# Six transformer layers with windowed attention, token shift and gated feed-forward

A Trainium2 kernel in raw Bass, and a series of changes to it. Each change is traced through the code, then its result is given.

The residual stream `X` stays in SBUF as eight batches of 512 tokens, and `all_layers` runs 51 iterations of eight steps over it, one batch of one layer per iteration. Each engine runs its own `cycle(n, p)`; attention stages of a `Pair` (a group of four heads on two token tiles) follow each other by the fixed lags `LAG_T` to `LAG_Y`, and the feed-forward of batch `n - 2`, up to its `down`, runs beside them. For that feed-forward the sync queue loads the shifted rows into `f_sh`, VectorE computes statistics and normalises into `f_xn`, TensorE transposes the result into `p_ta`, and ScalarE and VectorE split it into `f_xh` and `f_xl`. The two PSUM banks `p_ta` and `p_tb` are shared by all transposes and by the feed-forward products. Inside `all_layers` only counting semaphores order the engines, and each wait names the count that the producer or the last reader must have reached.

## The inputs

The reference program's inputs, by name, type and shape:

~~~text
L0_attn_x: float32 [8, 512, 128]
L0_attn_P_q: float32 [16, 128, 64]
L0_attn_P_k: float32 [16, 128, 64]
L0_attn_P_v: float32 [16, 128, 64]
L0_attn_P_o: float32 [16, 128, 64]
L0_ffn_Wqkv: float32 [6, 128, 3072]
L0_ffn_q_scale: float32 [6, 64]
L0_ffn_k_scale: float32 [6, 64]
L0_ffn_Wo: float32 [6, 1024, 128]
L0_ffn_ln_g: float32 [6, 128]
L0_ffn_ln_b: float32 [6, 128]
L0_ffn_W1: float32 [6, 128, 682]
L0_ffn_b1: float32 [6, 682]
L0_ffn_W2: float32 [6, 341, 128]
L0_ffn_b2: float32 [6, 128]
~~~

## The kernel

This version passes the check below. Parts that the changes do not touch are left out, as marked.

~~~python
from contextlib import ExitStack
import numpy as np
import concourse.bass as bass
from concourse import mybir
F32 = mybir.dt.float32
F32R = mybir.dt.float32r
BF16 = mybir.dt.bfloat16
ALU = mybir.AluOpType
ACT = mybir.ActivationFunctionType
AX = mybir.AxisListType
NB = 8
T = 512
D = 128
P = 128
MT = T // P
H = 16
DH = 64
DEPTH = 6
NI = DEPTH * NB
WIN = 32
G = 4
HG = H // G
CQ = HG * DH
WP = T // (2 * WIN)
KW = 3 * WIN
XC = WIN + T
DI = int(D * 4 * 2 / 3)
FCH = [(o, min(P, DI - o)) for o in range(0, DI, P)]
NF = len(FCH)
STEPS = H
NEG = -1e30
LN_EPS = 1e-5
def ge(engine, sem, count):
    if isinstance(count, int) and count <= 0:
        return
    engine.wait_ge(sem, count)
# ... lines 37 to 45 left out
def at(b, j, lag, batches=NB):
    c = j - lag
    if not 0 <= b * STEPS + c < batches * STEPS:
        return None
    return At(b, c)
def every_step(engine, step, drain):
    for b in range(NB):
        for j in range(STEPS):
            step(b, j, b % 2)
    for j in range(drain):
        step(NB, j, 0)
def shifted_loads(sp, x_sh, X, batch, done):
    src, dst = tokens(X, batch).rearrange("p (m d) -> p m d", d=D), x_sh.rearrange("p (m d) -> p m d", d=D)
    half = D // 2
    sp.dma_start(dst[:, :, 0:half], src[:, :, 0:half]).then_inc(done, 16)
    sp.dma_start(dst[1:P, :, half:D], src[0:P - 1, :, half:D]).then_inc(done, 16)
    sp.dma_start(dst[0:1, 1:MT, half:D], src[P - 1:P, 0:MT - 1, half:D]).then_inc(done, 16)
def tokens(X, batch):
    return X[:, batch * T:(batch + 1) * T]
F_X, F_LOGITS, F_DIAGONAL = 8, 2, 4
F_O, F_T, F_Z, F_V = 4, 5, 7, 13
F_BANKS = 5
F_TILES = ((0, 3), (1, 2))
def first_attention(nc, dram, X, ident, banks, w, A, S, X0, kept):
    with ExitStack() as ctx:
        sb = lambda name, shape, dt=F32: ctx.enter_context(nc.sbuf_tensor("f_" + name, shape, dt))
        sem = lambda name: ctx.enter_context(nc.semaphore("f_" + name))
# ... lines 73 to 78 left out
        QK = sb("QK", [P, 3, 2, T])
        E = sb("E", [P, 2, 4, T])
# ... lines 81 to 86 left out
        V = sb("V", [P, MT, H * DH])
        O = sb("O", [P, 2, T])
        OT = sb("OT", [P, 8, MT, P])
# ... lines 90 to 108 left out
        def tiles(s):
            for n in range(4):
                yield n, F_TILES[s.pos % 2][n // 2], 4 * s.k + n
# ... lines 112 to 119 left out
        with nc.Block() as block:
            @block.sync
            def _(sp):
# ... lines 123 to 137 left out
                for b in range(NB):
                    sp.wait_ge(x_out, b + 1)
                    sp.dma_start(tokens(X0, b), tokens(X, b)).then_inc(kept, 16)
                    if b == 0:
# ... lines 142 to 224 left out
                def high_w(n):
                    part, c = halves[n]
                    if n % 2 == 0:
                        act.wait_ge(w_loaded[part], 16)
                    act.activation(wh[part][:, c], pw[part][:, c], ACT.Copy).then_inc(w_hi, 1)
                def high_x(b):
                    act.wait_ge(xt_loaded[b % 2], 16 * (b // 2 + 1))
                    ge(act, v_ready, (b - 1) * 8)
                    act.activation(xh[:, b % 2, :], xt_sb[:, b % 2, :], ACT.Copy).then_inc(xh_ready, 1)
# ... lines 234 to 241 left out
                    def projected():
                        if a:
                            pair, part = (a.k // 2) % 3, a.pos % 2
                            act.wait_ge(y_ready, a.k + 1)
                            ge(act, logits_ready, 2 * (a.k - part - 4))
                            act.activation(QK[:, pair, part, :], p_y[:, :], ACT.Copy, scale=1.0 if part else 8.0).then_inc(y_out, 1)
# ... lines 248 to 260 left out
                    def values():
                        if r and r.pos < 8:
                            i, half = divmod(r.pos, 2)
                            act.wait_ge(v_ready, r.batch * 8 + r.pos + 1)
                            ge(act, o_ready, (r.batch - 1) * 8 + r.pos + 1)
                            act.activation(V[:, i, half * T:half * T + T], p_vt[:, :], ACT.Copy).then_inc(v_out, 1)
# ... lines 267 to 287 left out
            def _(pool):
# ... lines 289 to 291 left out
                def step(b, j, odd):
# ... lines 293 to 303 left out
                    def power(batch):
                        pool.wait_ge(var_ready, batch + 1)
                        pool.tensor_tensor(rstd[:, :], ve[:, :], mhalf[:, :], ALU.pow).then_inc(rstd_ready, 1)
                    if last and j == F_Z + 2:
                        power(last.batch)
# ... lines 309 to 312 left out
            def _(dve):
                def low_w(n):
                    part, c = halves[n]
                    dve.wait_ge(w_hi, (0, 2, 1, 3, 4, 5).index(n) + 1)
                    dve.tensor_tensor(wl[part][:, c], pw[part][:, c], wh[part][:, c].bitcast(F32), ALU.subtract).then_inc(w_lo, 1)
                def low_x(b):
                    dve.wait_ge(xh_ready, b + 1)
                    dve.tensor_tensor(xl[:, b % 2, :], xt_sb[:, b % 2, :], xh[:, b % 2, :].bitcast(F32), ALU.subtract).then_inc(xl_ready, 1)
# ... lines 321 to 326 left out
                def step(b, j, odd):
# ... lines 328 to 340 left out
                    def diagonals(turn):
                        if g:
                            for n, i, tile in tiles(g):
                                if n // 2 == turn:
# ... lines 345 to 348 left out
                                    ins = dve.scalar_tensor_tensor(diag_only[:, n, :], E[:, g.par, n, i * P:(i + 1) * P], 1.0,
                                                                   ident[:, :], ALU.mult, ALU.mult,
                                                                   accum_out=ediag[:, g.par, n:n + 1])
                            ins.then_inc(diag_ready, 1)
# ... lines 353 to 366 left out
                    def add(batch):
                        dve.wait_ge(z_ready, (batch + 1) * 16)
                        ge(dve, x_out, batch)
                        if batch == 0:
                            dve.wait_ge(x_loaded, 16)
                        dve.tensor_tensor(xn[:, :], tokens(X, batch), p_z[:, :], ALU.add).then_inc(sum_ready, 1)
                    def stats(batch):
                        dve.wait_ge(sum_ready, batch + 1)
                        statistics(dve, xn, st, ag, ve, stats_ready, aggr_ready, var_ready, batch)
                    def norms():
                        if last and j == F_Z:
# ... lines 378 to 380 left out
                        if last and j == F_Z + 3:
                            normalise(dve, xn, ag, rstd, rstd_ready, tokens(X, last.batch), x_out, last.batch)
                        if b == NB and j == STEPS - 1:
                            add(NB - 1)
                            stats(NB - 1)
                            normalise(dve, xn, ag, rstd, rstd_ready, tokens(X, NB - 1), x_out, NB - 1)
                    diagonals(0)
                    diagonals(1)
# ... lines 389 to 401 left out
                    if b == 7 and j == 1:
                        dve.tensor_copy(A["masks"][:, :, :], masks_f[:, :, 0:2 * KW])
                        dve.tensor_copy(A["ident_b"][:, :], ident[:, :])
                every_step(dve, step, STEPS)
def statistics(dve, x, st, ag, ve, stats_ready, aggr_ready, var_ready, n):
    for i in range(MT):
        ins = dve.bn_stats(st[:, i, :], x[:, i * D:(i + 1) * D])
    ins.then_inc(stats_ready, 1)
    dve.wait_ge(stats_ready, n + 1)
    dve.memset(ve[:, :], 0.0)
    for i in range(MT):
        ins = dve.bn_aggr(ag[:, i, :], st[:, i, :])
    ins.then_inc(aggr_ready, 1)
    dve.wait_ge(aggr_ready, n + 1)
    dve.tensor_scalar(ve[:, :], ag[:, :, 1], LN_EPS, None, ALU.add).then_inc(var_ready, 1)
def normalise(dve, x, ag, rstd, rstd_ready, out, done, n):
    dve.wait_ge(rstd_ready, n + 1)
    for i in range(MT):
        ins = dve.tensor_scalar(out[:, i * D:(i + 1) * D], x[:, i * D:(i + 1) * D], ag[:, i, 0:1], rstd[:, i:i + 1],
                                ALU.subtract, ALU.mult)
    ins.then_inc(done, 1)
class Weights:
    def __init__(self, nc, ctx):
        sb = lambda name, shape: ctx.enter_context(nc.sbuf_tensor(name, shape, F32))
        self.scales = sb("w_scales", [P, 2, DH])
        self.out = sb("w_out", [P, 8, D])
        self.w1 = sb("w_w1", [P, 2 * DI])
        self.w2 = sb("w_w2", [P, 2, NF, D])
        self.cols = sb("w_cols", [P, 2 + 2 * NF])
    def up_loads(self, dram, layer):
        return ((self.w1[:, :], dram["w1"][layer]), (self.cols[:, :], dram["cols"][layer]))
    def down_load(self, dram, layer):
        return self.w2[:, layer % 2, :, :], dram["w2"][layer]
NP = STEPS // 2
LAG_T, LAG_S, LAG_PT, LAG_O, LAG_Y = 2, 4, 6, 7, 7
P_BIAS, P_NORM, P_TURN, P_GATE, P_GATES, P_GELU, P_VALUES, P_X = 1, 1, 2, 3, 4, 5, 6, 7
class Pair:
    def __init__(self, k):
        self.k, self.pos, self.batch = k, k % NP, k // NP
        self.g, self.half = self.pos // 2, self.pos % 2
        self.group = self.batch * G + self.g
        self.par, self.gpar = k % 2, self.g % 2
        self.layer, self.first = self.batch // NB, self.batch % NB == 0
def pair_at(n, p, lag):
    k = n * NP + p - lag
    return Pair(k) if 0 <= k < NI * NP else None
def prepared(n):
    if n == 0:
        return 0
    return n // NB + 1 if n % NB == 4 and n // NB + 1 < DEPTH else None
def layer_constants(nc, ctx):
    made = {}
    def sb(name, shape, dt=F32):
        made[name] = ctx.enter_context(nc.sbuf_tensor("a_" + name, shape, dt))
# ... lines 456 to 463 left out
def layer_buffers(nc, ctx, made):
    def sb(name, shape, dt=F32):
        made[name] = ctx.enter_context(nc.sbuf_tensor("a_" + name, shape, dt))
# ... lines 467 to 471 left out
    sb("sq", [P, 4 * CQ])
    for n in ("ssq", "ssqc", "rn"):
        sb(n, [P, 2, 4 * HG])
    for n in ("u", "r"):
        sb(n, [P, 2, 4 * CQ])
    sb("v", [P, 4 * CQ])
    sb("QK", [P, 2, 4, XC])
    for n in ("V_even", "V_odd"):
        sb(n, [P, G, MT, CQ])
    sb("E", [P, 2, 8, KW])
    sb("PN", [P, 2, 4, 2 * P])
    for n in ("negmax", "esum", "erec"):
        sb(n, [P, 2, 8])
    sb("PT", [P, 2, 8, P])
    sb("OT", [P, 2, 2, CQ])
    for n in ("w1h", "w1l"):
        sb(n, [P, 2, 2 * DI], F32R)
    sb("bias", [P, 2, 2 * NF])
    for n in ("f_sh", "f_xn"):
        sb(n, [P, T])
    sb("st", [P, MT, 6])
    sb("ag", [P, MT, 2])
    for n in ("ve", "rstd"):
        sb(n, [P, MT])
    for n in ("f_xh", "f_xl"):
        sb(n, [P, T], F32R)
    for n in ("gate", "h"):
        sb(n, [P, NF, T])
def layer_pads(nc, ctx, A):
    sem = lambda name: ctx.enter_context(nc.semaphore("c_" + name))
    zeroed, made = sem("zeroed"), sem("made")
    with nc.Block() as block:
        @block.gpsimd
        def _(pool):
            pool.memset(A["minus_half"][:, :], -0.5).then_inc(zeroed, 1)
            pool.memset(A["QK"][:, :, :, 0:WIN], 0.0).then_inc(zeroed, 1)
            pool.memset(A["PN"][:, :, :, :], 0.0).then_inc(zeroed, 1)
            pool.memset(A["h"][:, NF - 1, :], 1.0).then_inc(zeroed, 1)
            pool.wait_ge(zeroed, 4)
        @block.vector
        def _(dve):
            dve.memset(A["V_even"][0:WIN, :, 0, :], 0.0).then_inc(made, 1)
            dve.memset(A["f_sh"][0:1, D // 2:D], 0.0).then_inc(made, 1)
            dve.memset(A["gate"][:, NF - 1, :], 0.0).then_inc(made, 1)
            dve.wait_ge(made, 3)
def high_weights(act, A, raw, g):
    return act.activation(A["wh"][:, g, :], raw, ACT.Copy)
def low_weights(dve, A, raw, g):
    return dve.tensor_tensor(A["wl"][:, g, :], raw, A["wh"][:, g, :].bitcast(F32), ALU.subtract)
def rotation(dve, A, w, m):
    swap = lambda x: x.rearrange("p s (h f) -> p s h f", h=2)
    dve.tensor_tensor(A["rot_c"][:, m, :, :], A["tabs_c"][:, m, :, :], w.scales[:, :, :], ALU.mult)
    return dve.tensor_tensor(swap(A["rot_s"][:, m, :, :]), swap(A["tabs_s"][:, m, :, :]), swap(w.scales[:, :, :])[:, :, ::-1, :],
                             ALU.mult)
def all_layers(nc, X, ident, psum, banks, A, w, dram, S, kept):
    raw, wh, wl, rot_c, rot_s, masks, ident_b, minus_half = (
        A[n] for n in ("raw", "wh", "wl", "rot_c", "rot_s", "masks", "ident_b", "minus_half"))
    x_sh, xh, xl, sq, ssq, ssqc, rn, u, v, r = (
        A[n] for n in ("x_sh", "xh", "xl", "sq", "ssq", "ssqc", "rn", "u", "v", "r"))
    QK, V_even, V_odd, E, PN, negmax, esum, erec, PT, OT = (
        A[n] for n in ("QK", "V_even", "V_odd", "E", "PN", "negmax", "esum", "erec", "PT", "OT"))
    w1h, w1l, bias, f_sh, f_xn, f_xh, f_xl, gate, h = (
        A[n] for n in ("w1h", "w1l", "bias", "f_sh", "f_xn", "f_xh", "f_xl", "gate", "h"))
    st, ag, ve, rstd = (A[n] for n in ("st", "ag", "ve", "rstd"))
    p_qk, p_vo, p_ta, p_tb, p_y = banks[0:2], banks[2], banks[5], banks[6], banks[7]
    p_t = (p_ta, p_tb)
    p_s = psum[:, 3:5, 0:4 * KW]
    def every_iteration(engine, cycle):
        for n in range(NI + 3):
            for p in range(NP):
                cycle(n, p)
    def done(n, p, lag):
        return max(0, min(n * NP + p - lag + 1, NI * NP))
    def split_at(n, p):
        g = p // 2 - 1 if n % NB == NB - 1 and p in (2, 4, 6) else G - 1 if n % NB == 0 and n and p == 0 else None
        if g is None:
            return None
        last = n if g < G - 1 else n - 1
        layer = last // NB + 1
        return (layer, g, last * NP + 2 * g + 2) if layer < DEPTH else None
    up_column = lambda c, part: slice(DI * (1 - part) + FCH[c][0], DI * (1 - part) + FCH[c][0] + FCH[c][1])
    with nc.Block() as block:
        @block.sync
        def _(sp):
            moved = {}
            def move_values(a):
                name = f"v_moved{a.half}_{a.layer}"
                m = 2 * a.half
                sp.wait_ge(S["v_out"], a.k + 1)
                ge(sp, S[name], moved.get(name, 0))
                sp.dma_start(V_even[WIN:KW, a.g, m:m + 2, :], V_odd[0:64, a.g, m:m + 2, :]).then_inc(S[name], 16)
                later = slice(m + 1, min(m + 3, MT))
                sp.dma_start(V_even[0:WIN, a.g, later, :], V_odd[KW:P, a.g, later.start - 1:later.stop - 1, :]).then_inc(S[name], 16)
                moved[name] = moved.get(name, 0) + 32
            def load_raw(layer, g):
                sp.wait_ge(S["w_lo"], G * layer + max(0, g - 1))
                ge(sp, S[f"raw{g % 2}"], 16 * (2 * (layer - 1) + g // 2))
                sp.dma_start(raw[:, g % 2, :], dram["qkv"][layer][:, g, :]).then_inc(S[f"raw{g % 2}"], 16)
            def cycle(n, p):
                a = pair_at(n, p, 0)
                if a:
                    move_values(a)
                f = n - 2
                if p == 0 and 0 <= f < NI:
                    sp.wait_ge(S["x_out"], f + 1)
                    ge(sp, S["normed"], f)
                    shifted_loads(sp, f_sh, X, f % NB, S["f_loaded"])
                if p == 1 and 1 <= n < NI - 1:
                    sp.wait_ge(S["xt"], n + 1)
                    ge(sp, S["f_out"], n + 2 - NB)
                    shifted_loads(sp, x_sh, X, (n + 1) % NB, S["x_loaded"])
                l, i = n // NB + 1, n % NB
                if l < DEPTH:
                    if (i, p) == (1, 2):
                        load_raw(l, 0)
                        load_raw(l, 1)
                        ge(sp, S["rot"], MT * (l - 1))
                        sp.dma_start(w.scales[:, :, :], dram["scales"][l].partition_broadcast(P)).then_inc(S["scales"], 16)
                    if (i, p) in ((NB - 1, 3), (NB - 1, 5)):
                        load_raw(l, (p + 1) // 2)
                    if (i, p) == (2, 3):
                        sp.wait_ge(S["biased"], 2 * l)
                        sp.wait_ge(S["w1_lo"], l)
                        for dst, src in w.up_loads(dram, l):
                            sp.dma_start(dst, src).then_inc(S["w1"], 16)
                    if (i, p) == (3, 3):
                        ge(sp, S["down"], (l - 1) * NB)
                        dst, src = w.down_load(dram, l)
                        sp.dma_start(dst, src).then_inc(S["w2"], 16)
                for g in range(G):
                    back = n * NP + p - (2 * g + 2 + LAG_Y)
                    layer = back // (NB * NP) + 1
                    if back >= 0 and back % (NB * NP) == (NB - 1) * NP and layer < DEPTH:
                        sp.wait_ge(S["y"], back + 2 * g + 2)
                        ge(sp, S["wo"], 16 * (G * (layer - 1) + g))
                        sp.dma_start(w.out[:, 2 * g:2 * g + 2, :], dram["wo"][layer][:, 2 * g:2 * g + 2, :]).then_inc(S["wo"], 16)
            sp.wait_ge(S["xt"], 1)
            shifted_loads(sp, x_sh, X, 1, S["x_loaded"])
            every_iteration(sp, cycle)
            for name, count in moved.items():
                sp.wait_ge(S[name], count)
            sp.wait_ge(S["x_loaded"], 48 * NI)
            sp.wait_ge(S["f_loaded"], 48 * NI)
            sp.wait_ge(S["wo"], 16 * G * (DEPTH - 1))
            for name in ("raw0", "raw1", "w1"):
                sp.wait_ge(S[name], 32 * (DEPTH - 1))
            for name in ("scales", "w2"):
                sp.wait_ge(S[name], 16 * (DEPTH - 1))
        @block.tensor
        def _(pe):
            def transpose_x(n):
                pe.wait_ge(S["x_loaded"], 48 * (n + 1))
                ge(pe, S["xl"], n)
                ge(pe, S["h"], NF * (n - 3) + 1)
                ge(pe, S["pt_out1"], done(n - 1, P_X, LAG_PT))
                for i in range(MT):
                    ins = pe.transpose(p_tb[:, i * P:(i + 1) * P], x_sh[:, i * P:(i + 1) * P], ident[:, :])
                ins.then_inc(S["xt"], 1)
            def turn(n):
                f = n - 2
                if 0 <= f < NI:
                    pe.wait_ge(S["normed"], f + 1)
                    ge(pe, S["h"], NF * f)
                    pe.wait_ge(S["qk_out0"], done(n, P_TURN, LAG_T))
                    for i in range(MT):
                        ins = pe.transpose(p_ta[:, i * P:(i + 1) * P], f_xn[:, i * P:(i + 1) * P], ident[:, :])
                    ins.then_inc(S["turned"], 1)
            def up(n, p, c, part, bank):
                f = n - 2
                if 0 <= f < NI:
                    l = f // NB
                    if bank is p_ta:
                        pe.wait_ge(S["qk_out0"], done(n, p, LAG_T))
                    else:
                        pe.wait_ge(S["pt_out1"], done(n, p, LAG_PT))
                    if part == 0:
                        if f % NB == 0 and c == 0:
                            pe.wait_ge(S["w1_lo"], l + 1)
                        pe.wait_ge(S["f_xl"], f + 1)
                        ge(pe, S["xl"], min(n, NI))
                        ge(pe, S["gate"], NF * f + c)
                    else:
                        pe.wait_ge(S["gate"], NF * (f + 1))
                        ge(pe, S["f_out"], f)
                        ge(pe, S["h"], NF * f + c)
                    col, rows = up_column(c, part), FCH[c][1]
                    pe.matmul(bank[0:rows, :], w1h[:, l % 2, col], f_xh[:, :], start=True, stop=False)
                    pe.matmul(bank[0:rows, :], w1l[:, l % 2, col], f_xh[:, :], start=False, stop=False)
                    pe.matmul(bank[0:rows, :], w1h[:, l % 2, col], f_xl[:, :], start=False, stop=True).then_inc(S["up"], 1)
            def down(n):
                f = n - 3
                if 0 <= f < NI:
                    l = f // NB
                    if f % NB == 0:
                        ge(pe, S["w2"], 16 * l)
                    pe.wait_ge(S["h"], NF * (f + 1))
                    pe.wait_ge(S["qk_out1"], done(n, P_GELU, LAG_T))
                    ge(pe, S["gate"], NF * min(f + 2, NI))
                    for c in range(NF):
                        rows = FCH[c][1] + (c == NF - 1)
# ... lines 672 to 711 left out
            def transpose_qk(n, p, mm):
                t = pair_at(n, p, LAG_T)
                if t:
# ... lines 715 to 719 left out
                    if mm == 1:
                        if p in (P_GATE, P_GATES):
                            ge(pe, S["gate"], NF * f + 1 + (p == P_GATES) if f >= 0 else 0)
                        if p == P_VALUES:
                            ge(pe, S["h"], NF * f + 1 if f >= 0 else 0)
                        if p == P_X and n + 1 < NI:
                            pe.wait_ge(S["xl"], n + 2)
                        if p == P_BIAS and prepared(n) is not None:
                            pe.wait_ge(S["biased"], 2 * prepared(n) + 2)
                    for c in range(4):
                        ins = pe.transpose(p_t[mm][:, c * P:(c + 1) * P], r[:, t.par, mm * 512 + c * P:mm * 512 + (c + 1) * P], ident[:, :])
                    ins.then_inc(S[f"qkt{mm}"], 1)
            def transpose_probs(n, p, hp):
                t = pair_at(n, p, LAG_PT)
                if t:
                    f = n - 2
                    pe.wait_ge(S[f"pn{hp}"], t.k + 1)
                    pe.wait_ge(S[f"qk_out{hp}"], done(n, p - hp, LAG_T))
                    if n == NI:
                        pe.wait_ge(S[f"pt_out{hp}"], t.k)
                        if hp == 1 and p > P_GATE:
                            pe.wait_ge(S["gate"], NF * f + p - P_GATE)
                    if hp == 0:
                        if p == P_TURN:
                            ge(pe, S["f_xl"], f + 1)
                        if p == P_GATES:
                            ge(pe, S["gate"], NF * (f + 1))
                        if p == P_VALUES:
                            ge(pe, S["h"], NF * f + 2 if f >= 0 else 0)
                        if p == P_X:
                            ge(pe, S["h"], NF * (f + 1))
                    if hp == 1 and p == P_GELU + 1:
                        ge(pe, S["f_out"], f)
                    for i in range(4):
                        first = KW if i % 2 else 0
                        ins = pe.transpose(p_t[hp][:, i * P:(i + 1) * P], PN[:, t.par, 2 * hp + i // 2, first:first + P], ident[:, :])
                    ins.then_inc(S[f"pt{hp}"], 1)
            def outputs(n, p):
                a, o = pair_at(n, p, 0), pair_at(n, p, LAG_O)
                if o:
# ... lines 760 to 763 left out
                    if o.half:
                        pe.wait_ge(S[f"v_moved0_{o.layer}"], (group + 1) * 32)
                    pe.wait_ge(S["v_out"], a.k if a else NI * NP)
                    ge(pe, S["o_out"], o.k)
                    for hp in range(2):
                        for i in range(4):
                            keys = slice(0, P if i % 2 else KW)
                            V = (V_odd if i % 2 else V_even)[keys, o.g, 2 * o.half + i // 2, :]
# ... lines 772 to 799 left out
            def output_projection(n, p):
                y = pair_at(n, p, LAG_Y)
                if y:
                    pe.wait_ge(S["o_out"], y.k + 1)
                    if y.pos == 0:
                        ge(pe, S["x_out"], y.batch)
                    if y.first and y.half == 0:
                        ge(pe, S["wo"], 16 * (G * (y.layer - 1) + y.g + 1))
# ... lines 808 to 814 left out
            def cycle(n, p):
                project(n, p, 0)
                transpose_probs(n, p, 1)
                outputs(n, p)
                logits(n, p)
                transpose_qk(n, p, 0)
                if p == P_BIAS:
                    shifts(n)
                if p == P_GATE:
                    up(n, p, 0, 0, p_tb)
                if p == P_X and n + 1 < NI:
                    transpose_x(n + 1)
                project(n, p, 1)
                if p == P_TURN:
                    turn(n)
                if p == P_GATES:
                    up(n, p, 1, 0, p_tb)
                if p == P_VALUES:
                    up(n, p, 0, 1, p_tb)
                if p == P_X:
                    up(n, p, 2, 1, p_ta)
                values(n, p)
                if p == P_GATES:
                    up(n, p, 2, 0, p_ta)
                if p == P_VALUES:
                    up(n, p, 1, 1, p_ta)
                transpose_qk(n, p, 1)
                output_projection(n, p)
                transpose_probs(n, p, 0)
                if p == P_GELU:
                    down(n)
# ... lines 846 to 848 left out
        def _(act):
            def high_x(n):
                act.wait_ge(S["xt"], n + 1)
                ge(act, S["v"], (n - 1) * NP)
                act.activation(xh[:, n % 2, :], p_tb[:, :], ACT.Copy).then_inc(S["xh"], 1)
            def turned(n):
                f = n - 2
                if 0 <= f < NI:
                    act.wait_ge(S["turned"], f + 1)
                    ge(act, S["up"], 2 * NF * f)
                    act.activation(f_xh[:, :], p_ta[:, :], ACT.Copy).then_inc(S["f_xh"], 1)
            def gate_out(n, c, bank):
                f = n - 2
                if 0 <= f < NI:
                    rows = FCH[c][1]
                    act.wait_ge(S["up"], 2 * NF * f + c + 1)
                    ge(act, S["h"], NF * (f - 1) + c + 1)
                    if c == 0 and f % NB == 0:
                        act.wait_ge(S["biased"], 2 * (f // NB + 1))
                    act.activation(gate[0:rows, c, :], bank[0:rows, :], ACT.Identity,
                                   bias=bias[0:rows, f // NB % 2, 2 * c:2 * c + 1]).then_inc(S["gate"], 1)
            def gelu(n):
                f = n - 2
                if 0 <= f < NI:
                    act.wait_ge(S["gate"], NF * (f + 1))
                    act.activation(gate[:, :, :], gate[:, :, :], ACT.Gelu).then_inc(S["gelu"], 1)
            def split_up(n):
                l = prepared(n)
                if l is not None:
                    ge(act, S["w1"], 32 * l)
                    ge(act, S["up"], 2 * NF * NB * (l - 1))
                    act.activation(w1h[:, l % 2, :], w.w1[:, :], ACT.Copy, scale=w.cols[:, 0:1]).then_inc(S["w1_hi"], 1)
            def split_qkv(n, p):
                split = split_at(n, p)
                if split:
                    layer, g, count = split
                    act.wait_ge(S["v"], count)
                    act.wait_ge(S[f"raw{g % 2}"], 16 * (2 * (layer - 1) + g // 2 + 1))
                    high_weights(act, A, raw[:, g % 2, :], g).then_inc(S["w_hi"], 1)
            def probs(n, p, hp):
                t = pair_at(n, p, LAG_PT)
                if t:
                    act.wait_ge(S[f"pt{hp}"], t.k + 1)
                    ge(act, S["o"], t.k - 1)
                    act.activation(PT[:, t.par, 4 * hp:4 * hp + 4, :], p_t[hp].rearrange("p (n q) -> p n q", n=4),
                                   ACT.Copy).then_inc(S[f"pt_out{hp}"], 1)
            def outputs(n, p):
                o = pair_at(n, p, LAG_O)
                if o:
                    act.wait_ge(S["o"], o.k + 1)
                    ge(act, S["y"], o.k - 1)
                    act.activation(OT[:, o.par, :, :], p_vo.rearrange("p (e t) -> p e t", e=2),
                                   ACT.Copy).then_inc(S["o_out"], 1)
            def squares(n, p, mm):
                a = pair_at(n, p, 0)
                if a:
                    act.wait_ge(S["qk"], 2 * a.k + mm + 1)
                    ge(act, S["summed"], a.k)
                    act.activation(sq[:, mm * 512:(mm + 1) * 512], p_qk[mm][:, :], ACT.Square).then_inc(S[f"sq{mm}"], 1)
# ... lines 908 to 922 left out
            def exps(n, p, hp, turn):
                s = pair_at(n, p, LAG_S)
                if s:
                    act.wait_ge(S["max"], s.k + 1)
                    ge(act, S[f"pn{hp}"], s.k - 1)
                    for i in (2 * turn, 2 * turn + 1):
                        k, col = 4 * hp + i, (2 * hp + i // 2) * KW
                        ins = act.activation(E[:, s.par, k, :], p_s[:, i % 2, col:col + KW], ACT.Exp,
                                             bias=negmax[:, s.par, k:k + 1], accum_out=esum[:, s.par, k:k + 1])
                    if turn:
                        ins.then_inc(S[f"exp{hp}"], 1)
            def cycle(n, p):
                probs(n, p, 1)
                outputs(n, p)
                squares(n, p, 0)
                queries_and_keys(n, p, 0)
                if p == P_GATE:
                    gate_out(n, 0, p_tb)
                if p == P_X and n + 1 < NI:
                    high_x(n + 1)
                squares(n, p, 1)
                if p == P_TURN:
                    turned(n)
                if p == P_GATES:
                    gate_out(n, 1, p_tb)
                exps(n, p, 0, 0)
                exps(n, p, 0, 1)
                if p == P_GATES:
                    gate_out(n, 2, p_ta)
                queries_and_keys(n, p, 1)
                values(n, p)
                probs(n, p, 0)
                exps(n, p, 1, 0)
                exps(n, p, 1, 1)
                if p == P_GELU:
                    gelu(n)
                if p == 0:
                    split_up(n)
                split_qkv(n, p)
# ... lines 962 to 965 left out
        def _(pool):
            def power(n, p):
                a = pair_at(n, p, 0)
                if a:
                    pool.wait_ge(S["red"], a.k + 1)
                    ge(pool, S["r0"], a.k - 1)
                    pool.tensor_tensor(rn[:, a.par, :], ssqc[:, a.par, :], minus_half[:, :], ALU.pow).then_inc(S["rn"], 1)
# ... lines 973 to 994 left out
            def cycle(n, p):
                power(n, p)
                probs(n, p, 0)
                probs(n, p, 1)
                units(n, p, 1)
                units(n, p, 0)
                f = n - 2
                if p == 0 and 0 <= f < NI:
                    pool.wait_ge(S["var"], f + 1)
                    pool.tensor_tensor(rstd[:, :], ve[:, :], minus_half[:, 0:MT], ALU.pow).then_inc(S["rstd"], 1)
            every_iteration(pool, cycle)
        @block.vector
        def _(dve):
            def low_x(n):
                dve.wait_ge(S["xh"], n + 1)
                dve.tensor_tensor(xl[:, n % 2, :], p_tb[:, :], xh[:, n % 2, :].bitcast(F32), ALU.subtract).then_inc(S["xl"], 1)
            def turned(n):
                f = n - 2
                if 0 <= f < NI:
                    dve.wait_ge(S["f_xh"], f + 1)
                    ge(dve, S["up"], 2 * NF * f)
                    dve.tensor_tensor(f_xl[:, :], p_ta[:, :], f_xh[:, :].bitcast(F32), ALU.subtract).then_inc(S["f_xl"], 1)
            def product(n, c, bank):
                f = n - 2
                if 0 <= f < NI:
                    rows = FCH[c][1]
                    dve.wait_ge(S["up"], 2 * NF * f + NF + c + 1)
                    dve.wait_ge(S["gelu"], f + 1)
                    ge(dve, S["down"], f)
                    dve.scalar_tensor_tensor(h[0:rows, c, :], bank[0:rows, :], bias[0:rows, f // NB % 2, 2 * c + 1:2 * c + 2],
                                             gate[0:rows, c, :], ALU.add, ALU.mult).then_inc(S["h"], 1)
            def feed_forward_out(n):
                f = n - 3
                if 0 <= f < NI:
                    dve.wait_ge(S["down"], f + 1)
                    out = tokens(X, f % NB)
                    dve.tensor_tensor(out, out, p_tb[:, :], ALU.add).then_inc(S["f_out"], 1)
            def stats(n):
                f = n - 2
                if 0 <= f < NI:
                    dve.wait_ge(S["f_loaded"], 48 * (f + 1))
                    statistics(dve, f_sh, st, ag, ve, S["stats"], S["aggr"], S["var"], f)
            def norm(n):
                f = n - 2
                if 0 <= f < NI:
                    ge(dve, S["turned"], f)
                    normalise(dve, f_sh, ag, rstd, S["rstd"], f_xn[:, :], S["normed"], f)
            def split_up(n):
                l = prepared(n)
                if l is not None:
                    dve.wait_ge(S["w1_hi"], l + 1)
                    dve.scalar_tensor_tensor(w1l[:, l % 2, :], w.w1[:, :], w.cols[:, 0:1], w1h[:, l % 2, :].bitcast(F32), ALU.mult,
                                             ALU.subtract).then_inc(S["w1_lo"], 1)
            def biases(n):
                l = prepared(n)
                if l is not None:
                    dve.wait_ge(S["shift"], l + 1)
                    for rows, cols in ((P, slice(0, 2 * NF - 2)), (FCH[-1][1], slice(2 * NF - 2, 2 * NF))):
                        dve.tensor_tensor(bias[0:rows, l % 2, cols], w.cols[0:rows, 2 + cols.start:2 + cols.stop], p_tb[0:rows, cols],
                                          ALU.add).then_inc(S["biased"], 1)
            def split_qkv(n, p):
                split = split_at(n, p)
                if split:
                    layer, g, count = split
                    dve.wait_ge(S["w_hi"], G * layer + g + 1)
                    low_weights(dve, A, raw[:, g % 2, :], g).then_inc(S["w_lo"], 1)
# ... lines 1061 to 1106 left out
            def clamp(n, p):
                a = pair_at(n, p, 0)
                if a:
                    dve.wait_ge(S["summed"], a.k + 1)
                    ge(dve, S["rn"], a.k - 1)
                    dve.tensor_scalar(ssqc[:, a.par, :], ssq[:, a.par, :], 1e-24, None, ALU.max).then_inc(S["red"], 1)
# ... lines 1113 to 1119 left out
            def residual(n):
                b = n - 1
                if 0 <= b < NI:
                    dve.wait_ge(S["y"], (b + 1) * NP)
                    if b == 0:
                        dve.wait_ge(kept, 16 * NB)
                    out = tokens(X, b % NB)
                    dve.tensor_tensor(out, out, p_y[:, :], ALU.add).then_inc(S["x_out"], 1)
            def cycle(n, p):
                if p == P_X:
                    residual(n)
                maxima(n, p)
                if p == P_VALUES:
                    product(n, 0, p_tb)
                if p == P_X and n + 1 < NI:
                    low_x(n + 1)
                cosines(n, p, 0)
                if p == P_TURN:
                    turned(n)
                if p == P_VALUES:
                    product(n, 1, p_ta)
                if p == P_X:
                    product(n, 2, p_ta)
                sines(n, p, 0)
                norms(n, p)
                if p == P_BIAS:
                    split_up(n)
                    biases(n)
                cosines(n, p, 1)
                clamp(n, p)
                sines(n, p, 1)
                if p == P_NORM:
                    norm(n)
                reciprocals(n, p, 0)
                if p == 0:
                    stats(n)
                if p == P_GELU:
                    feed_forward_out(n)
                reciprocals(n, p, 1)
                add(n, p)
                split_qkv(n, p)
            low_x(0)
            every_iteration(dve, cycle)
LAYER_SEMS = ("xt xh xl x_loaded f_loaded qk_out0 qk_out1 pt0 pt1 pt_out0 pt_out1 v_out o_out o y pn0 pn1 exp0 exp1 logits r0 r1 "
              "qkt0 qkt1 sq0 sq1 qk v max red u u_rot rec0 rec1 rn v_rot0 v_rot1 summed x_out weights w_hi w_lo raw0 raw1 scales "
              "wo w1 w2 w1_hi w1_lo shift biased rot normed turned f_xh f_xl up gate gelu h down f_out var rstd stats "
              "aggr").split() + [f"v_moved{i}_{layer}" for i in range(2) for layer in range(DEPTH)]
def semaphores(nc, ctx, prefix, names):
    return {n: ctx.enter_context(nc.semaphore(prefix + n)) for n in names}
def last_norm(nc, X, X0, out):
    with ExitStack() as ctx:
        sb = lambda name, shape: ctx.enter_context(nc.sbuf_tensor("n_" + name, shape, F32))
        sem = lambda name: ctx.enter_context(nc.semaphore("n_" + name))
        y, x0 = sb("y", [P, NB, T]), sb("x0", [P, NB, T])
        x0_loaded, sum_ready = sem("x0_loaded"), sem("sum_ready")
        st, ag = sb("st", [P, NB, MT, 6]), sb("ag", [P, NB, MT, 2])
        ve, rstd, minus_half = sb("ve", [P, NB, MT]), sb("rstd", [P, NB, MT]), sb("minus_half", [P, MT])
        stats_ready, aggr_ready, var_ready, rstd_ready, y_ready, half_set, stored = (
            sem(n) for n in ("stats_ready", "aggr_ready", "var_ready", "rstd_ready", "y_ready", "half_set", "stored"))
        with nc.Block() as block:
# ... lines 1180 to 1191 left out
            def _(pool):
                pool.memset(minus_half[:, :], -0.5).then_inc(half_set, 1)
                pool.wait_ge(half_set, 1)
                for b in range(NB):
                    pool.wait_ge(var_ready, b + 1)
                    pool.tensor_tensor(rstd[:, b, :], ve[:, b, :], minus_half[:, :], ALU.pow).then_inc(rstd_ready, 1)
            @block.sync
            def _(sp):
                sp.dma_start(x0[:, :, :], X0.rearrange("p (b t) -> p b t", b=NB)).then_inc(x0_loaded, 16)
                for b in range(NB):
                    sp.wait_ge(y_ready, b + 1)
                    sp.dma_start(out[:, b * MT:(b + 1) * MT, :], y[:, b, :].rearrange("p (n d) -> p n d", d=D)).then_inc(stored, 16)
                sp.wait_ge(stored, 16 * NB)
def build(nc, dram, out):
    with ExitStack() as ctx:
        X = ctx.enter_context(nc.sbuf_tensor("X", [P, NB * T], F32))
        ident = ctx.enter_context(nc.sbuf_tensor("ident", [P, P], F32))
        psum = ctx.enter_context(nc.psum_tensor("bank", [P, 8, 512], F32))
        banks = [psum[:, i, :] for i in range(8)]
        X0 = nc.dram_tensor("x0_kept", (P, NB * T), F32).ap()
        ident_loaded = ctx.enter_context(nc.semaphore("ident_loaded"))
        with nc.Block() as block:
            @block.sync
            def _(sp):
                sp.dma_start(ident[:, :], dram["ident"]).then_inc(ident_loaded, 16)
                sp.wait_ge(ident_loaded, 16)
        with ExitStack() as inner:
            w = Weights(nc, inner)
            A = layer_constants(nc, inner)
            S = semaphores(nc, inner, "a_", LAYER_SEMS)
            kept = inner.enter_context(nc.semaphore("kept"))
# ... lines 1223 to 1251 left out
def kernel(**inputs):
# ... lines 1253 to 1279 left out
    dram = {n[3:]: nc.dram_tensor(n, a.shape, F32, kind="ExternalInput").ap() for n, a in arrays.items()}
    out = nc.dram_tensor("out", (P, NB * MT, D), F32, kind="ExternalOutput").ap()
# ... lines 1282 to 1286 left out
~~~

## The check

Each version is built for the chip and then run in the instruction-level simulator with its race detector on. The run must end, and the outputs must be finite and agree with the reference within bounds. A version can fail by a data race (a PSUM bank conflict among them), a semaphore race, a deadlock, NaN or inf, wrong values, a read of memory that it has not written, or a refusal by the build. The simulator fills memory that was never written with NaN and refuses most reads of bytes that still belong to an earlier tile.

## Change 1, to the kernel above

~~~diff
--- before.py
+++ after.py
@@ -487,8 +487,7 @@
     for n in ("w1h", "w1l"):
         sb(n, [P, 2, 2 * DI], F32R)
     sb("bias", [P, 2, 2 * NF])
-    for n in ("f_sh", "f_xn"):
-        sb(n, [P, T])
+    sb("f_sh", [P, T])
     sb("st", [P, MT, 6])
     sb("ag", [P, MT, 2])
     for n in ("ve", "rstd"):
@@ -530,8 +529,8 @@
         A[n] for n in ("x_sh", "xh", "xl", "sq", "ssq", "ssqc", "rn", "u", "v", "r"))
     QK, V_even, V_odd, E, PN, negmax, esum, erec, PT, OT = (
         A[n] for n in ("QK", "V_even", "V_odd", "E", "PN", "negmax", "esum", "erec", "PT", "OT"))
-    w1h, w1l, bias, f_sh, f_xn, f_xh, f_xl, gate, h = (
-        A[n] for n in ("w1h", "w1l", "bias", "f_sh", "f_xn", "f_xh", "f_xl", "gate", "h"))
+    w1h, w1l, bias, f_sh, f_xh, f_xl, gate, h = (
+        A[n] for n in ("w1h", "w1l", "bias", "f_sh", "f_xh", "f_xl", "gate", "h"))
     st, ag, ve, rstd = (A[n] for n in ("st", "ag", "ve", "rstd"))
     p_qk, p_vo, p_ta, p_tb, p_y = banks[0:2], banks[2], banks[5], banks[6], banks[7]
     p_t = (p_ta, p_tb)
@@ -574,7 +573,7 @@
                 f = n - 2
                 if p == 0 and 0 <= f < NI:
                     sp.wait_ge(S["x_out"], f + 1)
-                    ge(sp, S["normed"], f)
+                    ge(sp, S["turned"], f)
                     shifted_loads(sp, f_sh, X, f % NB, S["f_loaded"])
                 if p == 1 and 1 <= n < NI - 1:
                     sp.wait_ge(S["xt"], n + 1)
@@ -634,7 +633,7 @@
                     ge(pe, S["h"], NF * f)
                     pe.wait_ge(S["qk_out0"], done(n, P_TURN, LAG_T))
                     for i in range(MT):
-                        ins = pe.transpose(p_ta[:, i * P:(i + 1) * P], f_xn[:, i * P:(i + 1) * P], ident[:, :])
+                        ins = pe.transpose(p_ta[:, i * P:(i + 1) * P], f_sh[:, i * P:(i + 1) * P], ident[:, :])
                     ins.then_inc(S["turned"], 1)
             def up(n, p, c, part, bank):
                 f = n - 2
@@ -737,8 +736,6 @@
                     pe.wait_ge(S[f"qk_out{hp}"], done(n, p - hp, LAG_T))
                     if n == NI:
                         pe.wait_ge(S[f"pt_out{hp}"], t.k)
-                        if hp == 1 and p > P_GATE:
-                            pe.wait_ge(S["gate"], NF * f + p - P_GATE)
                     if hp == 0:
                         if p == P_TURN:
                             ge(pe, S["f_xl"], f + 1)
@@ -1037,8 +1034,7 @@
             def norm(n):
                 f = n - 2
                 if 0 <= f < NI:
-                    ge(dve, S["turned"], f)
-                    normalise(dve, f_sh, ag, rstd, S["rstd"], f_xn[:, :], S["normed"], f)
+                    normalise(dve, f_sh, ag, rstd, S["rstd"], f_sh[:, :], S["normed"], f)
             def split_up(n):
                 l = prepared(n)
                 if l is not None:
~~~

The change drops `f_xn`, normalises `f_sh` in place, makes its reload wait on `turned`, and removes two waits, one on `gate` in `transpose_probs`. Two things are to be checked: whether at `n == NI` `transpose_probs` writes `p_tb` only after `gate_out` has read it, and whether the `f_sh` corner zeroed once in `layer_pads` holds what each later batch needs.

At `n == NI`, 48, `f` is 46. `up(n, p, 0, 0, p_tb)` fills bank 6 at step 3 and ACT's `gate_out(n, 0, p_tb)` reads it. The next PE writer of `p_tb` is `transpose_probs` with `hp` 1 at step 4: `LAG_PT` 6 gives pair 382. In earlier iterations `transpose_qk(n, 3, 1)` stands between and waits for `gate` at `NF * f + 1`; here `LAG_T` 2 gives pair 385, past 383, so it issues nothing.

The latest waits left on PE are `o_out` at 381 and `pt_out1` at 382, both raised at ACT's step 3 ahead of `gate_out`, and `pn1` at 383, for a pair whose `exps` ran at step 2. None follows the read. PE can write bank 6 while ACT reads it, which the Trainium skill's PSUM page names a bank collision.

`normalise` also overwrites `f_sh[0:1, D // 2:D]`, and `shifted_loads` never writes there, so from batch 1 the zero is gone. That departure could show only when outputs are compared; the collision comes during the run.

Verdict: it fails with a data race.

Result: the version failed with a data race.

~~~text
PsumBankConflict: PSUM bank conflict (core 0): Activation READ(bank) and the earlier PE WRITE(bank) both use PSUM bank 6, partitions 0-31, and nothing orders them: the earlier instruction is PE instruction #31987 and engine Activation is only synchronized with PE instructions through #31975. Two engines may not access one 2048-byte PSUM bank within the same 32-partition quadrant at the same time, reads included and whether or not their bytes overlap (here partitions 0-127 on PE and 0-127 on Activation): the bank is one single-ported RAM per partition and the hardware does not arbitrate. On trn2 the NEFF runs to completion and NRT reports TRAINIUM_NC_ERROR_TYPE_PSUM_COLLISION (NRT_EXEC_COMPLETED_WITH_ERR, code 1004), a colliding read can return corrupted data and a colliding Activation or DVE write is mostly dropped; measured for every pairing of a PE write, an Activation read or write and a DVE read or write in one block, clean across quadrants and across banks. Order the two with a semaphore wait, or put them on different banks. (neuron-cc's scheduler fences such pairs, in a pass concourse does not run; Tile serializes the accesses to each PSUM bank.)
[cut]
~~~

## Change 2, to the kernel above

~~~diff
--- before.py
+++ after.py
@@ -568,14 +568,14 @@
                 ge(sp, S[f"raw{g % 2}"], 16 * (2 * (layer - 1) + g // 2))
                 sp.dma_start(raw[:, g % 2, :], dram["qkv"][layer][:, g, :]).then_inc(S[f"raw{g % 2}"], 16)
             def cycle(n, p):
+                b = n - 1
+                if p == P_X and 0 <= b < NI:
+                    sp.wait_ge(S["x_out"], b + 1)
+                    ge(sp, S["normed"], b)
+                    shifted_loads(sp, f_sh, X, b % NB, S["f_loaded"])
                 a = pair_at(n, p, 0)
                 if a:
                     move_values(a)
-                f = n - 2
-                if p == 0 and 0 <= f < NI:
-                    sp.wait_ge(S["x_out"], f + 1)
-                    ge(sp, S["normed"], f)
-                    shifted_loads(sp, f_sh, X, f % NB, S["f_loaded"])
                 if p == 1 and 1 <= n < NI - 1:
                     sp.wait_ge(S["xt"], n + 1)
                     ge(sp, S["f_out"], n + 2 - NB)
~~~

The change moves the load of `f_sh` from `p == 0` to `P_X` of the iteration before, ahead of `move_values`. Two things are to be checked: whether `x_out` can reach `b + 1` without any transfer that the sync queue issues after this wait, and whether `normed` at `b` shows that every read of the earlier `f_sh` contents is over.

At step 7 of iteration `n` the new wait asks for `x_out` at `n`. `residual(n)` raises it, first in VectorE's cycle at `P_X`, after `y` reaches `8 * n`. The last pair of that count is `8n - 1`; `LAG_O` and `LAG_Y` of 7 put its `outputs` and `output_projection` at step 6. The sync queue issued `move_values` for that pair at step 7 of iteration `n - 1`. Newly behind the wait stand the moves of pairs `8n + 7` and `8n + 8`, whose `outputs` come at steps 6 and 7 of `n + 1`, and, when `n` is a multiple of 8 below 48, a `wo` load that the next layer's first batch reads from iteration `n + 1`. `x_out` needs none of them.

`f_sh` is read by `statistics` and `normalise` alone, since `turn` reads `f_xn`. `normed` at `b` is raised on the last `tensor_scalar` for batch `b - 1`, at step 1 of iteration `n`, so it is met before `residual(n)`. Before it, `normalise` waited for `rstd`, which the pool writes after `var`, which follows the `bn_stats` reads. All reads are over. Each batch is still loaded once, so `f_loaded` still gains 48 per batch, as `stats` expects.

Verdict: it passes the check.

Result: the version passed the check.

## Change 3, to the kernel above

~~~diff
--- before.py
+++ after.py
@@ -574,7 +574,7 @@
                 f = n - 2
                 if p == 0 and 0 <= f < NI:
                     sp.wait_ge(S["x_out"], f + 1)
-                    ge(sp, S["normed"], f)
+                    ge(sp, S["turned"], f)
                     shifted_loads(sp, f_sh, X, f % NB, S["f_loaded"])
                 if p == 1 and 1 <= n < NI - 1:
                     sp.wait_ge(S["xt"], n + 1)
~~~

The change makes the reload of `f_sh` wait on `turned` at `f` where it waited on `normed` at `f`. Two things are to be checked: whether `turned` at `f` implies that `normalise` has finished reading the previous batch from `f_sh`, and whether `turned` can reach `f` without anything the sync queue issues after this wait.

`turned` rises once per batch, on the last transpose in `turn`. For batch `f - 1` PE first waits for `normed` at `f`, which sits on the last of the four `tensor_scalar` instructions of `normalise`. That function began by waiting for `rstd`; the pool computes it after `var`, and `var` follows the wait on `stats` for the four `bn_stats` reads. `turned` at `f` therefore includes `normed` at `f`, and no read of the previous batch in `f_sh` is open when the reload starts.

The sync queue stands first at `x_out` with `f + 1`. VectorE raises it in `residual` at step 7 of iteration `f + 1`. Earlier in that in-order queue, at step 2, its `turned` waited for `f_xh` at `f`, and ACT raised that only after waiting for `turned` at `f`. Once the first wait opens, the second is already met, so no transfer behind it is needed. For `f` 0 `ge` returns without waiting; for `f` 47 the 47th `turned` comes at iteration 48, before the load at 49.

Verdict: it passes the check.

Result: the version passed the check.
